# A change to a kernel

A Trainium2 kernel in raw Bass. Each change is traced through the code before it is run; then its result is given, and at the end why.

## The inputs

From the reference program:

~~~python
kernel_name = 'mk_decoder_preln_d2_seqx_r4_f2d535'
~~~

The reference program's inputs, by name, type and shape:

~~~text
x: float32 [8, 256, 256]
ctx_1024: float32 [8, 256, 256]
mask_SxS2_ik0: int32 [256, 256]
L0_attn_W_Q: float32 [256, 1024]
L0_attn_b_Q: float32 [1024]
L0_attn_W_K: float32 [256, 256]
L0_attn_b_K: float32 [256]
L0_attn_W_V: float32 [256, 256]
L0_attn_b_V: float32 [256]
L0_attn_sink_scalars: float32 [64]
L0_attn_v_nulls: float32 [4, 256]
L0_attn_W_O: float32 [4, 256, 256]
L0_attn_W_O_bias: float32 [4, 256]
L0_xattn_Wq: float32 [256, 256]
L0_xattn_bq: float32 [256]
L0_xattn_Wk: float32 [256, 256]
L0_xattn_bk: float32 [256]
L0_xattn_Wv: float32 [256, 256]
L0_xattn_bv: float32 [256]
L0_xattn_scale: float32 [1, 1, 256]
L0_ffn_Wq: float32 [16, 64, 256]
L0_ffn_Wk: float32 [16, 64, 256]
L0_ffn_Wv: float32 [8, 64, 256]
L0_ffn_Ws: float32 [16, 8, 256]
L0_ffn_Wd: float32 [16, 8, 256]
L0_ffn_Wo: float32 [8, 256, 64]
L1_attn_context: float32 [2, 512, 192]
L1_attn_Wq: float32 [256, 1024]
L1_attn_Wk: float32 [192, 1024]
L1_attn_Wv: float32 [192, 1024]
L1_attn_Wout: float32 [1024, 256]
L1_attn_bout: float32 [256]
L1_xattn_w_q: float32 [256, 1024]
L1_xattn_w_k: float32 [256, 1024]
L1_xattn_w_v: float32 [256, 1024]
L1_xattn_out_w: float32 [256, 1024]
L1_xattn_out_b: float32 [256]
L1_ffn_w_in: float32 [1024, 256]
L1_ffn_w_out: float32 [256, 512]
L1_ffn_w1: float32 [1024, 256]
L1_ffn_w2: float32 [8, 256, 512]
L1_ffn_wg: float32 [2, 256]
L1_ffn_we: float32 [8, 256]
L1_ffn_gb: float32 [2]
L1_ffn_eb: float32 [8]
~~~

## The kernel

This version passes the check below. Parts that the changes do not touch are left out, as marked.

~~~python
from contextlib import ExitStack
import itertools
import math
import numpy as np
import concourse.bass as bass
from concourse import mybir
F32 = mybir.dt.float32
I32 = mybir.dt.int32
F32R = mybir.dt.float32r
ALU = mybir.AluOpType
ACT = mybir.ActivationFunctionType
AX = mybir.AxisListType
P = 128
B, T, D = 8, 256, 256
TILES = B * T // P
TT = T // P
CC = D // P
LN_EPS = 1e-5
class Scope:
# ... lines 20 to 23 left out
    def sb(self, name, shape, dtype=F32):
        return self.stack.enter_context(self.nc.sbuf_tensor(f"{self.prefix}_{name}", shape, dtype))
    def sem(self, name):
        handle = Scope.semaphores.enter_context(self.nc.semaphore(f"{self.prefix}_{name}"))
        Scope.of_stage.append(handle)
        return handle
    def sems(self, name, n):
        return [self.sem(f"{name}{i}") for i in range(n)]
class Steps:
    def __init__(self, eng, sem, base=0, per=None):
        self.eng, self.sem, self.base, self.per, self.n = eng, sem, base, per, 0
# ... lines 35 to 37 left out
    def wait(self):
        self.eng.wait_ge(self.sem, self.base + self.n)
# ... lines 40 to 44 left out
def alone(eng, sem, value, passed):
    eng.wait_ge(sem, value)
    eng.sem_inc(passed, 1)
def chunked(w):
    return w.rearrange("(k p) n -> p k n", p=P)
def over_partitions(v, n):
    return v.rearrange("(a n) -> a n", a=1).to_broadcast([P, n])
HERE, AHEAD, OLD = "new", "ahead", "old"
def wait(eng, sem, value):
    if not isinstance(value, int) or value > 0:
        eng.wait_ge(sem, value)
def wait_alone(eng, sem, value, passed):
    if not isinstance(value, int) or value > 0:
        alone(eng, sem, value, passed)
# ... lines 59 to 69 left out
def split_product(pe, out, lhsT, rhs, start, stop):
    pe.matmul(out, lhsT[0], rhs[0], start=start, stop=False)
    pe.matmul(out, lhsT[0], rhs[1], start=False, stop=False)
    return pe.matmul(out, lhsT[1], rhs[0], start=False, stop=stop)
# ... lines 74 to 83 left out
        before = [run * len(range(r, TILES, LN_RING)) for r in range(LN_RING)]
# ... lines 85 to 95 left out
        block = stack.enter_context(nc.Block())
        @block.sync
        def _(sp):
            for dst, src in loads:
                sp.dma_start(dst, src).then_inc(loaded, 16)
        @block.vector
        def _(dve):
            step = Steps(dve, norm.own, run * (TILES + 3))
            step.did(dve.memset(eps[:], LN_EPS))
            for t in range(TILES):
                step.did(dve.bn_stats(stats[:, t, :], x_all[:, t, :]))
            step.wait()
            for t in range(TILES):
                ins = dve.bn_aggr(mean_var[:, t, :], stats[:, t, :])
            ins.then_inc(variance_ready, 1)
            dve.wait_ge(std_ready, run + 1)
            step.link(dve.reciprocal(rstd[:], std[:]))
            step.link(dve.scalar_tensor_tensor(shift[:], mean_var[:, :, 0], -1.0, rstd[:], ALU.mult, ALU.mult))
            for t in range(TILES):
                r, again = t % LN_RING, t // LN_RING
                wait(dve, transposed[r], before[r] + again)
                dve.tensor_scalar(xn[:, r, :], x_all[:, t, :], rstd[:, t:t + 1], shift[:, t:t + 1],
                                  ALU.mult, ALU.add).then_inc(normalised[r], 1)
        @block.tensor
        def _(pe):
            for t in range(TILES):
                r, again = t % LN_RING, t // LN_RING
                pe.wait_ge(normalised[r], before[r] + again + 1)
                wait(pe, copied[r], before[r] + again)
                for c in range(CC):
                    ins = pe.transpose(psT[:, r, c, :], xn[:, r, c * P:(c + 1) * P], ident[:])
                ins.then_inc(transposed[r], 1)
        @block.scalar
        def _(act):
            act.wait_ge(variance_ready, run + 1)
            act.activation(std[:], mean_var[:, :, 1], ACT.Sqrt, bias=eps[:, 0:1]).then_inc(std_ready, 1)
            for t in range(TILES):
                r, again = t % LN_RING, t // LN_RING
                act.wait_ge(transposed[r], before[r] + again + 1)
                act.activation(xnT_all[:, t // TT, :, t % TT * P:(t % TT + 1) * P], psT[:, r],
                               ACT.Copy).then_inc(copied[r], 1)
BR, NH, DH = 4, 16, 16
PAIRS_OF_HEADS, QUADS, SLOTS = NH // 2, NH // 4, 3
PAIR_RING = 4
COLS = T + P
# ... lines 141 to 168 left out
def attention0(nc, norm, x_all, xnT_all, ident, psum, a):
    with ExitStack() as stack:
        s = Scope(nc, stack, "a0")
        wq, wqs = s.sb("wq", [P, CC, BR * D]), s.sb("wqs", [P, CC, BR * D])
        wk, wks, wv = s.sb("wk", [P, CC, D]), s.sb("wks", [P, CC, D]), s.sb("wv", [P, CC, D])
        wo = s.sb("wo", [P, BR * CC, D])
# ... lines 175 to 184 left out
        bo = s.sb("bo", [P, BR, D])
# ... lines 186 to 196 left out
        ctx = s.sb("ctx", [P, BR * TT, NH, DH + 1])
        total = s.sb("total", [P, BR * TT, NH])
        ctxn = s.sb("ctxn", [P, TT, BR * NH, DH])
        ctxT = s.sb("ctxT", [P, TT, 8, P])
        psS = [psum[:, 2 * x:2 * x + 2, :].rearrange("p k n -> p (k n)") for x in range(SLOTS)]
        loaded, v_x_here = s.sem("loaded"), s.sem("v_x_here")
# ... lines 203 to 215 left out
        consts, passed, own = s.sem("consts"), s.sem("passed"), s.sem("own_setup")
        loads = [(wk[:], chunked(a["wk"])), (wks[:], chunked(a["wks"])), (wv[:], chunked(a["wv"])),
# ... lines 218 to 224 left out
        block = stack.enter_context(nc.Block())
        @block.sync
        def _(sp):
            with sp.Fori(0, B) as b:
                sp.wait_ge(v_done, b)
                sp.dma_start(xnT[:], xnT_all[:, bass.ds(b, 1), :, :]).then_inc(v_x_here, 16)
        @block.tensor
        def _(pe):
            pe.wait_ge(loaded, 16 * len(loads))
            def score_slot(bb, step, x):
# ... lines 235 to 241 left out
                rows = [slice(32 * (u % 8 // 2), 32 * (u % 8 // 2) + 32) for u in heads]
# ... lines 243 to 258 left out
            def sum_half(b, quad, half, bank):
# ... lines 260 to 266 left out
                for tile in range(TT):
                    for h4 in range(4):
                        branches = w[:, (2 * k + h4 % 2) % PAIR_RING, h4 // 2, 2 * half:2 * half + 2, :]
                        out = psum[VCOLS * h4:VCOLS * h4 + VCOLS, bank, :].rearrange("p (r t) -> p r t", r=2)
                        cols, to = (slice(0, T), out) if tile == 0 else (slice(T, COLS), out[:, :, P:T])
# ... lines 272 to 401 left out
        def _(pool):
# ... lines 403 to 408 left out
            def body(b, new, ahead, old):
                exists = {HERE: new, AHEAD: ahead, OLD: old}
                per_batch = PAIRS_OF_HEADS * SLOTS
                for step, x in itertools.product(range(PAIRS_OF_HEADS), range(EVEN_POINTS)):
# ... lines 413 to 460 left out
                    if old and (step, x) == (5, 0):
                        x_b = x_all[:, bass.ds((b - 1) * TT, TT), :]
                        pool.tensor_tensor(x_b, x_b, bo[:, 0:1, :].to_broadcast([P, TT, D]), ALU.add).then_inc(x_biased, 1)
            over_batches(pool, body)
        @block.vector
        def _(dve):
            dve.wait_ge(loaded, 16 * len(loads))
# ... lines 468 to 479 left out
            dve.tensor_scalar(bo[:, 0, :], bo[:, 0, :], 1.0 / BR, None, ALU.mult).then_inc(consts, 1)
# ... lines 481 to 531 left out
            def threshold(quad, head):
# ... lines 533 to 535 left out
                for r in range(BR):
                    part = w[:, (2 * k + pair) % PAIR_RING, h, r, :]
# ... lines 538 to 575 left out
def linear_attention(nc, norm, x_all, xnT_all, ident, psum, a):
    with ExitStack() as stack:
        s = Scope(nc, stack, "x0")
        wq, wk, wv = (s.sb(n, [P, CC, D]) for n in ("wq", "wk", "wv"))
# ... lines 580 to 584 left out
        xnT, ctxT = s.sb("xnT", [P, CC, T]), s.sb("ctxT", [P, CC, T])
# ... lines 586 to 593 left out
        loaded, x_here, ctx_here = s.sem("loaded"), s.sem("x_here"), s.sem("ctx_here")
        consts, own_setup, own_act, passed = s.sem("consts"), s.sem("own_setup"), s.sem("own_act"), s.sem("passed")
# ... lines 596 to 601 left out
        loads = [(wq[:], chunked(a["wq"])), (wk[:], chunked(a["wk"])), (wv[:], chunked(a["wv"])),
# ... lines 603 to 606 left out
        block = stack.enter_context(nc.Block())
        @block.sync
        def _(sp):
            with sp.Fori(0, B) as b:
                sp.wait_ge(projected, b * 3)
                sp.dma_start(xnT[:], xnT_all[:, bass.ds(b, 1), :, :]).then_inc(x_here, 16)
                sp.dma_start(ctxT[:], a["ctxT"][bass.ds(b * D, D), :].rearrange("(k p) n -> p k n", p=P))\
                  .then_inc(ctx_here, 16)
        @block.tensor
        def _(pe):
            pe.wait_ge(loaded, 16 * len(loads))
# ... lines 618 to 658 left out
        def _(act):
            act.wait_ge(consts, 1)
            step = Steps(act, own_act)
            act.preload_act_table_set("natural_log_exp_and_others")
            step.link(act.activation(scale_e[:], scale_e[:], ACT.Exp))
            step.link(act.activation(scale_e[:], scale_e[:], ACT.Ln, bias=1.0))
            act.preload_act_table_set("sqrt_and_others")
            def body(b, new, ahead, old):
                if new:
                    act.wait_ge(squared, b + 1)
                    act.wait_ge(cubed, b + 1)
                    for i in range(2 * TT):
                        ins = act.activation(f2[:, i, :], f3[:, i, :], ACT.Square, accum_out=norm6[:, i:i + 1])
                    ins.then_inc(sixth, 1)
                    act.wait_ge(ratio_ready, b + 1)
                    act.activation(factor[:], factor[:], ACT.Sqrt).then_inc(factor_ready, 1)
                    act.wait_ge(factor_ready, b + 1)
                    for i, done in ((TT, None), (TT + 1, k_scaled), (0, None), (1, q_scaled)):
                        ins = act.activation(f3[:, i, :], f3[:, i, :], ACT.Copy, scale=factor[:, i:i + 1])
                        if done:
                            ins.then_inc(done, 1)
                if ahead:
                    act.wait_ge(features_raw, b + 2)
                    for i in range(2 * TT):
                        ins = act.activation(f2[:, i, :], f[:, i, :], ACT.Square, accum_out=norm2[:, i:i + 1])
                    ins.then_inc(squared, 1)
            over_batches(act, body)
        @block.gpsimd
        def _(pool):
            def body(b, new, ahead, old):
                if old:
                    alone(pool, o_made, b, passed)
                    x_b = x_all[:, bass.ds((b - 1) * TT, TT), :]
                    pool.tensor_tensor(x_b, x_b, o[:], ALU.add).then_inc(x_added, 1)
            over_batches(pool, body)
        @block.vector
        def _(dve):
            dve.wait_ge(loaded, 16 * len(loads))
# ... lines 697 to 766 left out
def top2(dve, step, v, mask, work, red, rev, groups):
    wide = lambda r: r.unsqueeze(2).to_broadcast([P, groups, 8])
    eq, rest = work
    for rank in range(2):
        src = v if rank == 0 else rest
# ... lines 772 to 782 left out
SH, SDH, SE = 16, 64, 8
SG = SH * SE
# ... lines 785 to 788 left out
KO = SE * SDH // P
# ... lines 790 to 811 left out
def top2_rank(dve, step, rank, v, mask, work, red, rev, groups):
    wide = lambda r: r.unsqueeze(2).to_broadcast([P, groups, 8])
    eq, rest = work
    src = v if rank == 0 else rest
# ... lines 816 to 825 left out
def switch_attention(nc, norm, x_all, xnT_all, ident, psum, a, ended):
    with ExitStack() as stack:
        s = Scope(nc, stack, "f0")
        wg, wv = s.sb("wg", [P, CC, 2 * SG]), s.sb("wv", [P, CC, SE * SDH])
        wq, wk = s.sb("wq", [P, CC, SH * SDH]), s.sb("wk", [P, CC, SH * SDH])
        wo = s.sb("wo", [P, KO, D])
# ... lines 832 to 834 left out
        loaded = s.sem("loaded")
        loads = [(wg[:], chunked(a["wg"])), (wv[:], chunked(a["wv"])), (rev[:], over_partitions(a["rev"], 8)),
# ... lines 837 to 860 left out
        stored, blocks_here, picks_here, blank = (s.sem(n) for n in ("stored", "blocks_here", "picks_here", "blank"))
# ... lines 862 to 869 left out
        block = stack.enter_context(nc.Block())
# ... lines 871 to 874 left out
        def _(sp):
            sp.dma_start(xnT[:], xnT_all[:, 0]).then_inc(x_here, 16)
            def body(b, more):
                rows = bass.ds(b * T, T)
                sp.wait_ge(chosen, b + 1)
                wait(sp, mixed, b * MIXES)
                sp.dma_start(mix_rows[rows].rearrange("(t p) e h -> p t (e h)", p=P), mix[:].rearrange("p t e h -> p t (e h)"))\
                  .then_inc(stored, 16)
                sp.dma_start(pick_rows[rows].rearrange("(t p) m j e -> p t (m j e)", p=P), pick[:]).then_inc(stored, 16)
                sp.wait_ge(pv_taken, b * TT + TT)
                if more:
                    sp.dma_start(xnT[:], xnT_all[:, bass.ds(b + 1, 1), :, :]).then_inc(x_here, 16)
                sp.dma_start(pv_rows[rows].rearrange("(t p) e d -> p t (e d)", p=P), pv[:]).then_inc(stored, 16)
                sp.wait_ge(stored, b * 48 + 48)
                sp.wait_ge(blank, 2)
                sp.dma_start(pv_groups[:], pv_rows[rows].rearrange("(g k) e d -> (k e) g d", k=GROUP)).then_inc(blocks_here, 16)
                for k in range(GROUP):
                    sp.dma_start(mix_blocks[k * SE:(k + 1) * SE, :, k, :],
                                 mix_rows[rows].rearrange("(g k) e h -> k e g h", k=GROUP)[k]).then_inc(blocks_here, 16)
                wait(sp, u_ready, b * TT)
                for k in range(GROUP):
                    sp.dma_start(pick_blocks[k * SPAIRS:(k + 1) * SPAIRS, :, k, :, :].rearrange("p g j e -> p g (j e)"),
                                 pick_rows[rows].rearrange("(g k) m j e -> k m g (j e)", k=GROUP)[k]).then_inc(picks_here, 16)
            body(0, True)
            with sp.Fori(0, B - 2) as i:
                body(i + 1, True)
            body(B - 1, False)
        @block.gpsimd
        def _(pool):
            for sem in ended:
                pool.sem_clear(sem)
            pool.memset(mix_blocks[:], 0.0).then_inc(blank, 1)
            pool.memset(pick_blocks[:], 0.0).then_inc(blank, 1)
            def body(b, new, ahead, old):
                scaling = list(units(b, 1, new, old, SPAIRS))
                for p in range(SPAIRS):
                    if scaling[p]:
                        k, n = scaling[p]
                        alone(pool, inverted, n + 1, pool_passed)
                        for h in range(2):
                            for t in range(TT):
                                w = weights[:, k % WRING, h, t, :]
                                ins = pool.tensor_scalar(w, w, sums[:, k, h, t:t + 1], None, ALU.mult)
                        ins.then_inc(scaled, 1)
            over_batches(pool, body)
        @block.tensor
        def _(pe):
            pe.wait_ge(loaded, 16 * len(loads))
# ... lines 923 to 990 left out
            def body(b, new, ahead, old):
# ... lines 992 to 999 left out
                for p in range(SPAIRS):
                    n = b * SPAIRS + p
                    if new:
# ... lines 1003 to 1005 left out
                        for t in range(TT):
                            for h in range(2):
                                rows = slice(SDH * h, SDH * h + SDH)
                                ins = pe.matmul(psum[:, S0 + h, t * T:(t + 1) * T], qT[rows, p, t * P:(t + 1) * P],
                                                kT[rows, p, :], start=True, stop=True)
# ... lines 1011 to 1041 left out
        def _(act):
            def body(b, new, ahead, old):
                exists = {HERE: new, AHEAD: ahead, OLD: old}
                turning = list(units(b, 2, new, old, SPAIRS))
                for p in range(SPAIRS):
                    n = b * SPAIRS + p
                    def take(kind, i, when, bank):
                        bb = b + batch_of[when]
                        if kind == "qk":
                            act.wait_ge(qk_ready, bb * QK_ITEMS + i + 1)
                            m = i // 2
                            act.activation((qT, kT)[i % 2][:, 2 * m:2 * m + 2, :],
                                           psum[:, bank, :].rearrange("p (j t) -> p j t", j=2),
                                           ACT.Copy, scale=(SDH ** -0.5 if i % 2 == 0 else 1.0)).then_inc(qk_taken, 1)
                        elif kind == "pv":
                            act.wait_ge(pv_ready, bb * TT + i + 1)
                            wait(act, stored, bb * 48)
                            act.activation(pv[:, i, :], psum[:, bank, :], ACT.Copy).then_inc(pv_taken, 1)
# ... lines 1060 to 1075 left out
                    if turning[p]:
# ... lines 1077 to 1079 left out
                        act.activation(turned_w[:, k % 2].rearrange("p h j t -> p h (j t)"), psum[:, T0:T0 + 2, :],
                                       ACT.Copy).then_inc(turned_taken, 1)
# ... lines 1082 to 1086 left out
        def _(dve):
            dve.wait_ge(loaded, 16 * len(loads))
            STEPS = TOP2_STEPS + 2
            def body(b, new, ahead, old):
# ... lines 1091 to 1093 left out
                def take(kind, i, when, bank):
# ... lines 1095 to 1100 left out
                    elif kind == "mix":
                        dve.wait_ge(mixed, bb * MIXES + i + 1)
                        tokens = slice(2 * i * GROUP, 2 * i * GROUP + 2 * GROUP)
# ... lines 1104 to 1158 left out
AH, AD = 8, 128
KEYS, CTX = 1024, 192
KB = KEYS // P
SHARPEN = 1.5
A1_PAIRS = AH * B
QUARTER = KEYS // 4
STAT_RING = 8
# ... lines 1166 to 1181 stand in the diff
        q_made, q_high, q_low = s.sem("q_made"), s.sem("q_high"), s.sem("q_low")
# ... lines 1183 to 1198 stand in the diff
            def project_kv(n):
                h, i = n // B, n % B
                if n >= B:
                    wait(pe, out_taken, n - B - 1)
                    wait(pe, kv_low, n)
                elif n >= 4:
# ... lines 1205 to 1215 stand in the diff
                                            wv[0:rows, c, h * AD:(h + 1) * AD], start=(c == 0), stop=(c == 1))
                ins.then_inc(kv_made, 1)
            def project_q(n):
                h, b = n // B, n % B
                if n >= B:
                    pe.wait_ge(kv_low, B)
                    pe.wait_ge(q_low, n)
# ... lines 1223 to 1231 stand in the diff
                h, b = n // B, n % B
                pe.wait_ge(q_low, n + 1)
                if b == 0:
                    pe.wait_ge(kv_low, (h + 1) * B)
                if u < 2:
# ... lines 1237 to 1239 left out
                for half in range(2):
                    cols = slice(half * 512, (half + 1) * 512)
                    ins = split_product(pe, psum[:, 2 * t + half, :], [z[:, h % 2, b, t * P:(t + 1) * P] for z in qT],
                                        [z[:, h % 2, cols] for z in kT], True, True)
# ... lines 1244 to 1252 left out
            def values(n):
                h = n // B
                pe.wait_ge(low_taken, 4 * n + 4)
                pe.wait_ge(q_low, min(n + 2 + B, A1_PAIRS))
                wait(pe, oT_ready, n)
                for j in range(KB):
                    ins = split_product(pe, psum[:, 6, 0:T], [z[:, h % 2, j, :] for z in v],
                                        [z[:, n % 2, j, :] for z in turned_w], j == 0, j == KB - 1)
# ... lines 1261 to 1271 stand in the diff
                project_q(n)
            for n in range(A1_PAIRS + 2):
                here = n < A1_PAIRS
                if here:
                    scores(2 * n)
                if 1 <= n <= A1_PAIRS:
# ... lines 1278 to 1280 left out
                if n + B < A1_PAIRS:
                    project_q(n + B)
                if here:
                    scores(2 * n + 1)
                    turn(2 * n)
                if 1 <= n <= A1_PAIRS:
                    values(n - 1)
                if n + B < A1_PAIRS:
# ... lines 1289 to 1294 stand in the diff
                    act.wait_ge(scored if n % B == 0 else summed, (n // B - 1) * B * (2 if n % B == 0 else 1))
                to = kT[0][:, n // B % 2, n % B * QUARTER:(n % B + 1) * QUARTER] if n % B < 4 else \
                    v[0][:, n // B % 2, 2 * (n % B - 4):2 * (n % B - 4) + 2, :].rearrange("p j d -> p (j d)")
                act.activation(to, kv_bank(n), ACT.Copy).then_inc(kv_high, 1)
            def q_hi(n):
                act.wait_ge(q_made, n + 1)
                wait(act, scored, 2 * (n - 2 * B + 1))
                act.activation(qT[0][:, n // B % 2, n % B, :], q_bank(n), ACT.Copy, scale=SHARPEN * AD ** -0.5).then_inc(q_high, 1)
            def high(u, half):
                act.wait_ge(turned, 2 * u + half + 1)
                wait(act, summed, u // TT - 1)
                act.activation(turned_w[0][:, u // TT % 2, 4 * half:4 * half + 4, u % TT * P:(u % TT + 1) * P],
                               psum[:, 4 + half, :].rearrange("p (j t) -> p j t", t=P), ACT.Copy).then_inc(high_taken, 1)
            def exps(u):
                act.wait_ge(max_ready, u + 1)
                wait(act, turned, 2 * (u - 1))
                wait(act, inverted, u - STAT_RING + 1)
                act.activation(weights[u % 2][:], psum[:, 2 * (u % 2):2 * (u % 2) + 2, :].rearrange("p a n -> p (a n)"),
                               ACT.Exp, bias=negmax[:, u % STAT_RING:u % STAT_RING + 1],
                               accum_out=sums[:, u % STAT_RING:u % STAT_RING + 1]).then_inc(exp_done, 1)
# ... lines 1315 to 1322 stand in the diff
                here = n < A1_PAIRS
                if n >= 1:
                    for half in range(2):
                        high(2 * n - 1, half)
                if here:
                    exps(2 * n)
                if n + B < A1_PAIRS:
# ... lines 1330 to 1333 left out
                    exps(2 * n + 1)
                if n >= 1:
                    take_oT(n - 1)
                if n + B < A1_PAIRS:
                    kv_hi(n + B)
# ... lines 1339 to 1349 stand in the diff
                          [z[:, n // B % 2, 2 * (n % B - 4):2 * (n % B - 4) + 2, :].rearrange("p j d -> p (j d)") for z in v])
                dve.tensor_tensor(lo, kv_bank(n), hi.bitcast(F32), ALU.subtract).then_inc(kv_low, 1)
            def q_lo(n):
                dve.wait_ge(q_high, n + 1)
                hi, lo = (z[:, n // B % 2, n % B, :] for z in qT)
                dve.scalar_tensor_tensor(lo, q_bank(n), SHARPEN * AD ** -0.5, hi.bitcast(F32), ALU.mult, ALU.subtract)\
# ... lines 1356 to 1361 left out
            def low(u, half):
                dve.wait_ge(high_taken, 2 * u + half + 1)
                hi, lo = (z[:, u // TT % 2, 4 * half:4 * half + 4, u % TT * P:(u % TT + 1) * P] for z in turned_w)
                dve.tensor_tensor(lo, psum[:, 4 + half, :].rearrange("p (j t) -> p j t", t=P), hi.bitcast(F32), ALU.subtract)\
# ... lines 1366 to 1370 left out
            def add_out(n):
                b = n % B
                dve.wait_ge(out_made, n + 1)
                dve.wait_ge(inverted, 2 * n + 2)
                if n < B:
                    dve.wait_ge(x_biased, b + 1)
                for t in range(TT):
                    x_t = x_all[:, b * TT + t, :]
# ... lines 1379 to 1385 stand in the diff
                here = n < A1_PAIRS
                if here:
                    row_max(2 * n)
                if 1 <= n <= A1_PAIRS:
                    for half in range(2):
# ... lines 1391 to 1393 left out
                    add_out(n - 2)
                if n + B < A1_PAIRS:
                    q_lo(n + B)
                if here:
                    row_max(2 * n + 1)
# ... lines 1399 to 1404 stand in the diff
PAIRS = CH // 2
MASKED = -1e9
PAIR_BESIDE = {0: [("qk", 6, HERE), ("v", 0, HERE)], 1: [("qk", 7, HERE), ("v", 1, HERE)],
               2: [("qk", 0, AHEAD), ("qk", 1, AHEAD)], 3: [("out", 0, OLD), ("out", 1, OLD)],
               4: [("v", 2, HERE), ("v", 3, HERE)], 5: [("qk", 2, AHEAD)],
# ... lines 1410 to 1413 left out
def cross_attention1(nc, norm, x_all, xnT_all, ident, psum, a):
    with ExitStack() as stack:
        s = Scope(nc, stack, "x1")
        HD = CH * CD
# ... lines 1418 to 1420 left out
        halves = lambda name, shape: [s.sb(f"{name}_{part}", [P] + shape, F32R) for part in ("hi", "lo")]
        wq, wk, wv = (halves(n, [CC, HD]) for n in ("wq", "wk", "wv"))
        wo, bo = halves("wo", [HD // P, D]), s.sb("bo", [P, D])
        mask = s.sb("mask", [P, TT, T])
        xT, ctxT, ctx_raw = halves("xT", [CC, T]), halves("ctxT", [2, CC, T]), s.sb("ctx_raw", [P, CC, T])
        qT, kT = ([s.sb(f"{n}_{part}", [P, PAIRS, T], F32R) for part in ("hi", "lo")] for n in ("qT", "kT"))
# ... lines 1427 to 1432 left out
        oT = halves("oT", [PAIRS, T])
        loaded, ctx_here, own_setup, passed = (s.sem(n) for n in ("loaded", "ctx_here", "own_setup", "passed"))
        qk_ready, qk_high, qk_taken, v_ready, v_taken = (
            s.sem(n) for n in ("qk_ready", "qk_high", "qk_taken", "v_ready", "v_taken"))
        scored, maxed, max_ready, exp_done, inverted, scaled, turned, turned_taken, summed, oT_ready = (
            s.sem(n) for n in ("scored", "maxed", "max_ready", "exp_done", "inverted", "scaled", "turned",
                               "turned_taken", "summed", "oT_ready"))
        w_high, w_low, x_high, x_low, ctx_high, ctx_low, oT_high = (
            s.sem(n) for n in ("w_high", "w_low", "x_high", "x_low", "ctx_high", "ctx_low", "oT_high"))
# ... lines 1442 to 1445 left out
        loads = [(raw[0], chunked(a["wq"])), (raw[1], chunked(a["wk"])), (raw[2], chunked(a["wv"])), (raw[3], chunked(a["wo"])),
                 (bo[:], over_partitions(a["bo"], D)), (mask_i, chunked(a["mask"]))]
        normalise(nc, norm, x_all, xnT_all, ident, psum, loads, loaded)
        block = stack.enter_context(nc.Block())
# ... lines 1450 to 1456 left out
        def _(sp):
            for b in range(B):
                if b >= 1:
                    sp.wait_ge(ctx_low, b)
                sp.dma_start(ctx_raw[:], a["ctxT"][b * D:(b + 1) * D, :].rearrange("(k p) n -> p k n", p=P))\
                  .then_inc(ctx_here, 16)
        @block.tensor
        def _(pe):
            def beside_pair(b, kind, i, when, new, ahead, old):
                bb = b + batch_of[when]
                if kind == "qk":
# ... lines 1468 to 1472 left out
                    if i % 2:
                        pe.wait_ge(w_low, 2)
                        pe.wait_ge(ctx_low, bb + 1)
                    else:
                        pe.wait_ge(w_low, 1)
                        pe.wait_ge(x_low, bb + 1)
                    for j in range(2):
                        lo = (i // 2 * 2 + j) * P
                        for c in range(CC):
                            ins = split_product(pe, qk_bank(i)[:, j * T:(j + 1) * T], [z[:, c, lo:lo + P] for z in (wq, wk)[i % 2]],
                                                [z[:, bb % 2, c, :] for z in ctxT] if i % 2 else [z[:, c, :] for z in xT], c == 0, c == CC - 1)
                    ins.then_inc(qk_ready, 1)
                elif kind == "v":
# ... lines 1486 to 1497 left out
                    for c in range(CC):
                        ins = split_product(pe, v_bank(i), [z[:, bb % 2, c, t * P:(t + 1) * P] for z in ctxT],
                                            [z[:, c, half * HALF:(half + 1) * HALF] for z in wv], c == 0, c == CC - 1)
                    ins.then_inc(v_ready, 1)
                else:
                    if i == 0:
                        pe.wait_ge(w_low, 4)
                        pe.wait_ge(oT_ready, bb * PAIRS + PAIRS)
# ... lines 1506 to 1508 left out
                    for k in range(PAIRS):
                        ins = split_product(pe, out_bank(i), [z[:, k, i * P:(i + 1) * P] for z in oT],
                                            [z[:, k, :] for z in wo], k == 0, k == PAIRS - 1)
                    ins.then_inc(out_ready, 1)
            def body(b, new, ahead, old):
                exists = {HERE: new, AHEAD: ahead, OLD: old}
                turning, valuing = list(units(b, 2, new, old, PAIRS)), list(units(b, 3, new, old, PAIRS))
                for p in range(PAIRS):
                    n = b * PAIRS + p
                    if new:
# ... lines 1519 to 1521 left out
                        for t in range(TT):
                            for k, (l, r) in enumerate(((0, 0), (0, 1), (1, 0))):
                                for h in range(2):
                                    rows = slice(CD * h, CD * h + CD)
                                    ins = pe.matmul(psum[:, S0 + h, t * T:(t + 1) * T], qT[l][rows, p, t * P:(t + 1) * P],
                                                    kT[r][rows, p, :], start=(k == 0), stop=(k == 2))
# ... lines 1528 to 1542 left out
                    if valuing[p]:
# ... lines 1544 to 1547 left out
                        wait(pe, oT_ready, n)
# ... lines 1549 to 1556 left out
        def _(act):
            act.wait_ge(loaded, 16 * len(loads))
            def weights_high(w, n):
                act.activation(w[0][:], raw[n], ACT.Copy).then_inc(w_high, 1)
            def x_split(bb):
                wait(act, qk_ready, (bb - 1) * QK + 7)
                act.activation(xT[0][:], xnT_all[:, bb], ACT.Copy).then_inc(x_high, 1)
            def ctx_split(bb):
                act.wait_ge(ctx_here, bb * 16 + 16)
                wait(act, v_ready, (bb - 1) * V)
                act.activation(ctxT[0][:, bb % 2], ctx_raw[:], ACT.Copy).then_inc(ctx_high, 1)
            def body(b, new, ahead, old):
                exists = {HERE: new, AHEAD: ahead, OLD: old}
                turning = list(units(b, 2, new, old, PAIRS))
                for p in range(PAIRS):
                    n = b * PAIRS + p
                    if b == -1 and p == 0:
                        weights_high(wq, 0)
                    if b == -1 and p == 1:
                        weights_high(wk, 1)
                    if b == -1 and p in (3, 4):
                        weights_high(wv if p == 3 else wo, p - 1)
# ... lines 1579 to 1590 left out
                    for kind, i, when in PAIR_BESIDE[p]:
                        if exists[when] and kind == "qk":
                            bb, m = b + batch_of[when], i // 2
                            act.wait_ge(qk_ready, bb * QK + i + 1)
                            act.activation((qT, kT)[i % 2][0][:, 2 * m:2 * m + 2, :],
                                           qk_bank(i).rearrange("p (j t) -> p j t", j=2),
                                           ACT.Copy, scale=scale_of[i % 2]).then_inc(qk_high, 1)
                    if turning[p]:
# ... lines 1599 to 1601 left out
                        act.activation(turned_w[:, k % 2].rearrange("p h j t -> p h (j t)"), psum[:, T0:T0 + 2, :],
                                       ACT.Copy).then_inc(turned_taken, 1)
            each_batch(act, body)
        @block.gpsimd
        def _(pool):
            def body(b, new, ahead, old):
                scaling = list(units(b, 1, new, old, PAIRS))
                for p in range(PAIRS):
                    if scaling[p]:
                        k, n = scaling[p]
                        alone(pool, inverted, n + 1, pool_passed)
                        for h in range(2):
                            for t in range(TT):
                                w = weights[:, k % WRING, h, t, :]
                                ins = pool.tensor_scalar(w, w, sums[:, k, h, t:t + 1], None, ALU.mult)
                        ins.then_inc(scaled, 1)
                    if old and p == 1:
                        x_b = x_all[:, bass.ds((b - 1) * TT, TT), :]
                        pool.tensor_tensor(x_b, x_b, bo[:].unsqueeze(1).to_broadcast([P, TT, D]),
                                           ALU.add).then_inc(x_biased, 1)
            pool.wait_ge(loaded, 16 * len(loads))
            each_batch(pool, body)
        @block.vector
        def _(dve):
            dve.wait_ge(loaded, 16 * len(loads))
# ... lines 1627 to 1629 left out
            def weights_low(w, n):
                dve.wait_ge(w_high, n + 1)
                dve.tensor_tensor(w[1][:], raw[n], w[0][:].bitcast(F32), ALU.subtract).then_inc(w_low, 1)
            def x_rest(bb):
                dve.wait_ge(x_high, bb + 1)
                dve.tensor_tensor(xT[1][:], xnT_all[:, bb], xT[0][:].bitcast(F32), ALU.subtract).then_inc(x_low, 1)
            def ctx_rest(bb):
                dve.wait_ge(ctx_high, bb + 1)
                dve.tensor_tensor(ctxT[1][:, bb % 2], ctx_raw[:], ctxT[0][:, bb % 2].bitcast(F32), ALU.subtract).then_inc(ctx_low, 1)
            def body(b, new, ahead, old):
                exists = {HERE: new, AHEAD: ahead, OLD: old}
                inverting, finishing = list(units(b, 1, new, old, PAIRS)), list(units(b, 3, new, old, PAIRS))
                for p in range(PAIRS):
# ... lines 1643 to 1668 left out
                    for kind, i, when in PAIR_BESIDE[p]:
# ... lines 1670 to 1672 left out
                        if kind == "qk":
                            m = i // 2
                            dve.wait_ge(qk_high, bb * QK + i + 1)
                            hi, lo = (part[:, 2 * m:2 * m + 2, :] for part in (qT, kT)[i % 2])
                            dve.scalar_tensor_tensor(lo, qk_bank(i).rearrange("p (j t) -> p j t", j=2), scale_of[i % 2],
                                                     hi.bitcast(F32), ALU.mult, ALU.subtract).then_inc(qk_taken, 1)
# ... lines 1679 to 1688 left out
                    if finishing[p]:
# ... lines 1690 to 1693 left out
                        dve.tensor_copy(oT[0][:, k, :], psum[:, O0, 0:T]).then_inc(oT_high, 1)
                        dve.wait_ge(oT_high, n + 1)
                        dve.tensor_tensor(oT[1][:, k, :], psum[:, O0, 0:T], oT[0][:, k, :].bitcast(F32), ALU.subtract)\
                           .then_inc(oT_ready, 1)
# ... lines 1698 to 1700 left out
def experts(nc, norm, x_all, xnT_all, ident, psum, a):
    with ExitStack() as stack:
# ... lines 1703 to 1711 left out
        pair = lambda name, shape: tuple(s.sb(f"{name}_{part}", [P] + shape, F32R) for part in ("hi", "lo"))
# ... lines 1713 to 1728 left out
        loaded, x_here, projected, silu_done, hidden_taken = (
            s.sem(n) for n in ("loaded", "x_here", "projected", "silu_done", "hidden_taken"))
        gates_ready, shifted, exp_done, own = s.sem("gates_ready"), s.sem("shifted"), s.sem("exp_done"), s.sem("own")
        routed_ready, routed_taken = s.sem("routed_ready"), s.sem("routed_taken")
        loads = [(wg[:], chunked(a["wg"])), (w_in[:], chunked(a["w_in"])), (w1[:], chunked(a["w1"])),
# ... lines 1734 to 1736 left out
        block = stack.enter_context(nc.Block())
# ... lines 1738 to 1743 left out
        def _(sp):
            sp.wait_ge(low, 1)
            sp.dma_start(w2[:], chunked(a["w2"])[:, KH // 2:KH, :]).then_inc(loaded, 16)
            with sp.Fori(0, B) as b:
                sp.wait_ge(low, b * (1 + NHID))
                sp.dma_start(xnT[:], xnT_all[:, bass.ds(b, 1), :, :]).then_inc(x_here, 16)
        @block.tensor
        def _(pe):
            pe.wait_ge(loaded, 16 * len(loads))
            with pe.Fori(0, B) as b:
# ... lines 1754 to 1777 left out
                for t in range(TT):
                    for r in range(NR):
# ... lines 1780 to 1786 left out
                        for k in range(KH):
                            cols = slice(0, D) if r == 0 else slice((r - 1) * 512, r * 512)
# ... lines 1789 to 1793 left out
        def _(act):
            act.wait_ge(loaded, 16 * len(loads))
            def round_hidden(b, n):
                act.wait_ge(hidden_taken, b * NHID + n + 1)
                act.activation(hidden_hi[:, n // KH, n % KH, :], hidden[:, n % 4, :], ACT.Copy).then_inc(high, 1)
            for n, (w, (hi, lo)) in enumerate(split):
                if n == WS - 1:
                    act.wait_ge(loaded, 16 * (len(loads) + 1))
                act.activation(hi, w[:], ACT.Copy).then_inc(high, 1)
            with act.Fori(0, B) as b:
                act.wait_ge(x_here, b * 16 + 16)
                act.activation(xnT_hi[:], xnT[:], ACT.Copy).then_inc(high, 1)
                act.wait_ge(shifted, b + 1)
                act.activation(expd[:], logits[:], ACT.Exp).then_inc(exp_done, 1)
                for n in range(NHID):
                    act.wait_ge(projected, b * NHID + n + 1)
                    if n >= 2:
                        act.wait_ge(hidden_taken, b * NHID + n - 1)
                    act.activation(silu[:, n % 2, :], psum[:, 4 + n % 3, 0:T], ACT.Silu).then_inc(silu_done, 1)
                    if n >= 1:
                        round_hidden(b, n - 1)
                round_hidden(b, NHID - 1)
        @block.vector
        def _(dve):
            dve.wait_ge(loaded, 16 * len(loads))
            for n, (w, (hi, lo)) in enumerate(split):
                dve.wait_ge(high, n + 1)
                dve.tensor_tensor(lo, w[:], hi.bitcast(F32), ALU.subtract).then_inc(low, 1)
            with dve.Fori(0, B) as b:
                dve.wait_ge(high, x_split(b))
                dve.tensor_tensor(xnT_lo[:], xnT[:], xnT_hi[:].bitcast(F32), ALU.subtract).then_inc(low, 1)
# ... lines 1825 to 1835 left out
                dve.tensor_tensor(by_group(logits), by_group(logits),
                                  top[:, :, 1:1 + NGR].unsqueeze(3).to_broadcast([P, TT, NGR, PER_GROUP]),
                                  ALU.subtract).then_inc(shifted, 1)
                def hidden_rest(b, n):
                    dve.wait_ge(high, hidden_split(b, n))
                    dve.tensor_tensor(hidden_lo[:, n // KH, n % KH, :], hidden[:, n % 4, :],
                                      hidden_hi[:, n // KH, n % KH, :].bitcast(F32), ALU.subtract).then_inc(low, 1)
# ... lines 1843 to 1889 left out
def build(nc, inputs, out):
    with ExitStack() as stack:
# ... lines 1892 to 1894 left out
        xnT_all = s.sb("xnT_all", [P, B, CC, T])
        ident = s.sb("ident", [P, P])
        psum = stack.enter_context(nc.psum_tensor("psum", [P, 8, 512], F32))
# ... lines 1898 to 1901 left out
            def _(sp):
                sp.dma_start(ident[:], inputs["ident"]).then_inc(x_loaded, 16)
                sp.dma_start(x_all[:], inputs["x"].rearrange("b (t p) d -> p (b t) d", p=P)).then_inc(x_loaded, 16)
                sp.wait_ge(x_loaded, 32)
# ... lines 1906 to 1922 left out
            def _(sp):
                sp.dma_start(out.rearrange("b (t p) d -> p (b t) d", p=P), x_all[:]).then_inc(stored, 16)
                sp.wait_ge(stored, 16)
# ... lines 1926 to 1935 left out
def _layouts(n):
# ... lines 1937 to 1939 left out
    cols = {v: (np.arange(BR * NH)[:, None] * DH + p[None, :]).ravel() for v, p in (("", plain), ("s", swapped))}
# ... lines 1941 to 1991 left out
~~~

## The check

Each version is built for the chip and then run in the instruction-level simulator with its race detector on. The run must end, and the outputs must be finite and agree with the reference within bounds. A version can fail by a data race, a semaphore race, a deadlock, NaN or inf, wrong values, a read of memory that it has not written, or a refusal by the build. The simulator fills memory that was never written with NaN and refuses most reads of bytes that still belong to an earlier tile.

## Change 1, to the kernel above

~~~diff
--- before.py
+++ after.py
@@ -1166,16 +1166,18 @@
 def attention1(nc, norm, x_all, xnT_all, ident, psum, a):
     with ExitStack() as stack:
         s = Scope(nc, stack, "a1")
-        wq, wo = s.sb("wq", [P, CC, AH * AD]), s.sb("wo", [P, AH, D])
-        wk, wv = s.sb("wk", [P, 2, AH * AD]), s.sb("wv", [P, 2, AH * AD])
+        halves = lambda name, shape: [s.sb(f"{name}_{part}", [P] + shape, F32R) for part in ("hi", "lo")]
+        wraw, wparts = s.sb("wraw", [P, 2, 3, 2 * AD]), halves("wparts", [2, 3, 2 * AD])
+        wv = s.sb("wv", [P, 2, AH * AD])
         bo = s.sb("bo", [P, D])
-        ctxT = s.sb("ctxT", [P, 2, KEYS])
+        ctxT, ctx_parts = s.sb("ctxT", [P, 2, KEYS]), halves("ctx", [2, KEYS])
+        xT = halves("xT", [2, CC, T])
         kT = [s.sb(f"kT_{part}", [P, 2, KEYS], F32R) for part in ("hi", "lo")]
         v = [s.sb(f"v_{part}", [P, 2, KB, AD], F32R) for part in ("hi", "lo")]
         qT = [s.sb(f"qT_{part}", [P, 2, B, T], F32R) for part in ("hi", "lo")]
         weights = [s.sb(f"weights{i}", [P, KEYS]) for i in range(2)]
         turned_w = [s.sb(f"turned_w_{part}", [P, 2, KB, T], F32R) for part in ("hi", "lo")]
-        oT = s.sb("oT", [P, T])
+        oT = halves("oT", [T])
         negmax, sums, inv = s.sb("negmax", [P, STAT_RING]), s.sb("sums", [P, STAT_RING]), s.sb("inv", [P, STAT_RING])
         loaded, passed, x_biased = s.sem("loaded"), s.sem("passed"), s.sem("x_biased")
         kv_made, kv_high, kv_low = s.sem("kv_made"), s.sem("kv_high"), s.sem("kv_low")
@@ -1183,16 +1185,32 @@
         scored, max_ready, exp_done, inverted = s.sem("scored"), s.sem("max_ready"), s.sem("exp_done"), s.sem("inverted")
         turned, high_taken, low_taken = s.sem("turned"), s.sem("high_taken"), s.sem("low_taken")
         summed, oT_ready, out_made, out_taken = s.sem("summed"), s.sem("oT_ready"), s.sem("out_made"), s.sem("out_taken")
-        loads = []
-        for dst, src in ((ctxT, a["ctxT"]), (wk, a["wk"]), (wv, a["wv"])):
+        ctx_high, ctx_low, x_high, x_low, oT_high, blank = (
+            s.sem(n) for n in ("ctx_high", "ctx_low", "x_high", "x_low", "oT_high", "blank"))
+        in_high, in_low, in_here, wo_high, wo_low, wo_here = (
+            s.sem(n) for n in ("in_high", "in_low", "in_here", "wo_high", "wo_low", "wo_here"))
+        def in_loads(h):
+            cols, to = slice(h * AD, (h + 1) * AD), wraw[:, h % 2]
+            return [(to[:, 0].rearrange("p (c n) -> p c n", c=CC), chunked(a["wq"])[:, :, cols]),
+                    (to[:, 1, 0:AD], a["wk"][0:P, cols]), (wraw[0:CTX - P, h % 2, 1, AD:2 * AD], a["wk"][P:CTX, cols])]
+        loads = in_loads(0) + [(wraw[:, 0, 2], chunked(a["wo"])[:, 0, :])]
+        for dst, src in ((ctxT, a["ctxT"]), (wv, a["wv"])):
             loads += [(dst[:, 0, :], src[0:P, :]), (dst[0:CTX - P, 1, :], src[P:CTX, :])]
-        loads += [(wq[:], chunked(a["wq"])), (wo[:], chunked(a["wo"])), (bo[:], over_partitions(a["bo"], D))]
+        loads += in_loads(1) + [(wraw[:, 1, 2], chunked(a["wo"])[:, 1, :]), (bo[:], over_partitions(a["bo"], D))]
         normalise(nc, norm, x_all, xnT_all, ident, psum, loads, loaded)
         block = stack.enter_context(nc.Block())
         def kv_bank(n):
             return psum[:, 2 * n % 8, 0:T] if n < B else psum[:, 7, 0:T]
         def q_bank(n):
             return psum[:, (2 * n + 1) % 8, 0:T] if n < B else psum[:, 6, T:2 * T]
+        @block.sync
+        def _(sp):
+            for h in range(2, AH):
+                sp.wait_ge(in_low, h - 1)
+                for dst, src in in_loads(h):
+                    sp.dma_start(dst, src).then_inc(in_here, 16)
+                sp.wait_ge(wo_low, h - 1)
+                sp.dma_start(wraw[:, h % 2, 2], chunked(a["wo"])[:, h, :]).then_inc(wo_here, 16)
         @block.tensor
         def _(pe):
             pe.wait_ge(loaded, 16 * len(loads))
@@ -1205,11 +1223,14 @@
                     pe.wait_ge(kv_low, n - 3)
                 if n == B:
                     pe.wait_ge(q_low, B)
+                if i == 0:
+                    pe.wait_ge(in_low, h + 1)
+                    pe.wait_ge(ctx_low, 2)
                 for j in range(1 if i < 4 else 2):
                     for c, rows in enumerate((P, CTX - P)):
                         if i < 4:
-                            ins = pe.matmul(kv_bank(n), wk[0:rows, c, h * AD:(h + 1) * AD],
-                                            ctxT[0:rows, c, i * QUARTER:(i + 1) * QUARTER], start=(c == 0), stop=(c == 1))
+                            ins = split_product(pe, kv_bank(n), [z[0:rows, h % 2, 1, c * AD:(c + 1) * AD] for z in wparts],
+                                                [z[0:rows, c, i * QUARTER:(i + 1) * QUARTER] for z in ctx_parts], c == 0, c == 1)
                         else:
                             lo = (2 * (i - 4) + j) * P
                             ins = pe.matmul(kv_bank(n)[:, j * AD:(j + 1) * AD], ctxT[0:rows, c, lo:lo + P],
@@ -1223,9 +1244,11 @@
                     wait(pe, oT_ready, n - B - 1)
                 elif n >= 4:
                     pe.wait_ge(q_low, n - 3)
+                pe.wait_ge(in_low, h + 1)
+                pe.wait_ge(x_low, n + 1)
                 for c in range(CC):
-                    ins = pe.matmul(q_bank(n), wq[:, c, h * AD:(h + 1) * AD], xnT_all[:, b, c, :],
-                                    start=(c == 0), stop=(c == CC - 1))
+                    ins = split_product(pe, q_bank(n), [z[:, h % 2, 0, c * AD:(c + 1) * AD] for z in wparts],
+                                        [z[:, n % 2, c, :] for z in xT], c == 0, c == CC - 1)
                 ins.then_inc(q_made, 1)
             def scores(u):
                 n, t = u // TT, u % TT
@@ -1261,11 +1284,13 @@
                 ins.then_inc(summed, 1)
             def out(n):
                 h = n // B
+                pe.wait_ge(wo_low, h + 1)
                 pe.wait_ge(oT_ready, n + 1)
                 pe.wait_ge(kv_low, min(n + 2 + B, A1_PAIRS))
                 wait(pe, out_taken, n)
                 for t in range(TT):
-                    ins = pe.matmul(psum[:, 7, t * D:(t + 1) * D], oT[:, t * P:(t + 1) * P], wo[:, h, :], start=True, stop=True)
+                    ins = split_product(pe, psum[:, 7, t * D:(t + 1) * D], [z[:, t * P:(t + 1) * P] for z in oT],
+                                        [z[:, h % 2, 2, :] for z in wparts], True, True)
                 ins.then_inc(out_made, 1)
             for n in range(B):
                 project_kv(n)
@@ -1289,6 +1314,14 @@
                     project_kv(n + B)
         @block.scalar
         def _(act):
+            act.wait_ge(loaded, 16 * len(loads))
+            act.wait_ge(blank, 1)
+            act.activation(wparts[0][:, 0, 0:2, :], wraw[:, 0, 0:2, :], ACT.Copy).then_inc(in_high, 1)
+            for c, rows in enumerate((P, CTX - P)):
+                act.activation(ctx_parts[0][0:rows, c, :], ctxT[0:rows, c, :], ACT.Copy).then_inc(ctx_high, 1)
+            def x_hi(n):
+                wait(act, q_made, n - 1)
+                act.activation(xT[0][:, n % 2], xnT_all[:, n % B], ACT.Copy).then_inc(x_high, 1)
             def kv_hi(n):
                 act.wait_ge(kv_made, n + 1)
                 if n >= B and n % B in (0, 4):
@@ -1315,8 +1348,11 @@
             def take_oT(n):
                 act.wait_ge(summed, n + 1)
                 wait(act, out_made, n)
-                act.activation(oT[:], psum[:, 6, 0:T], ACT.Copy).then_inc(oT_ready, 1)
+                act.activation(oT[0][:], psum[:, 6, 0:T], ACT.Copy).then_inc(oT_high, 1)
+            x_hi(0)
             for n in range(B):
+                if n + 1 < B:
+                    x_hi(n + 1)
                 kv_hi(n)
                 q_hi(n)
             for n in range(A1_PAIRS + 1):
@@ -1339,11 +1375,64 @@
         @block.gpsimd
         def _(pool):
             alone(pool, loaded, 16 * len(loads), passed)
+            for par in range(2):
+                ins = pool.memset(wraw[CTX - P:P, par, 1, AD:2 * AD], 0.0)
+            ins.then_inc(blank, 1)
+            alone(pool, blank, 1, passed)
+            def split_in(h):
+                wait_alone(pool, kv_made, (h - 1) * B, passed)
+                wait_alone(pool, q_made, (h - 1) * B, passed)
+                wait_alone(pool, in_here, 16 * 3 * (h - 1), passed)
+                hi, lo = (z[:, h % 2, 0:2, :] for z in wparts)
+                pool.tensor_copy(hi, wraw[:, h % 2, 0:2, :]).then_inc(in_high, 1)
+                alone(pool, in_high, h + 1, passed)
+                pool.tensor_tensor(lo, wraw[:, h % 2, 0:2, :], hi.bitcast(F32), ALU.subtract).then_inc(in_low, 1)
+            def split_wo(h):
+                wait_alone(pool, out_made, (h - 1) * B, passed)
+                wait_alone(pool, wo_here, 16 * (h - 1), passed)
+                hi, lo = (z[:, h % 2, 2, :] for z in wparts)
+                pool.tensor_copy(hi, wraw[:, h % 2, 2, :]).then_inc(wo_high, 1)
+                alone(pool, wo_high, h + 1, passed)
+                pool.tensor_tensor(lo, wraw[:, h % 2, 2, :], hi.bitcast(F32), ALU.subtract).then_inc(wo_low, 1)
+            def split_x(n):
+                alone(pool, x_low, n, passed)
+                alone(pool, q_made, n - 1, passed)
+                hi, lo = (z[:, n % 2] for z in xT)
+                pool.tensor_copy(hi, xnT_all[:, n % B]).then_inc(x_high, 1)
+                alone(pool, x_high, n + 1, passed)
+                pool.tensor_tensor(lo, xnT_all[:, n % B], hi.bitcast(F32), ALU.subtract).then_inc(x_low, 1)
+            alone(pool, in_low, 1, passed)
+            split_in(1)
+            split_wo(0)
             for b in range(B):
                 x_b = x_all[:, b * TT:(b + 1) * TT, :]
                 pool.tensor_tensor(x_b, x_b, bo[:].unsqueeze(1).to_broadcast([P, TT, D]), ALU.add).then_inc(x_biased, 1)
+                if b == 2:
+                    split_x(B)
+            split_wo(1)
+            for n in range(A1_PAIRS):
+                h = n // B
+                if n % B == 3 and 1 <= h < AH - 1:
+                    split_wo(h + 1)
+                if n % B == 4 and h + 2 < AH:
+                    split_in(h + 2)
+                if n + 1 + B < A1_PAIRS:
+                    split_x(n + 1 + B)
         @block.vector
         def _(dve):
+            dve.wait_ge(in_high, 1)
+            dve.tensor_tensor(wparts[1][:, 0, 0:2, :], wraw[:, 0, 0:2, :], wparts[0][:, 0, 0:2, :].bitcast(F32),
+                              ALU.subtract).then_inc(in_low, 1)
+            for c, rows in enumerate((P, CTX - P)):
+                dve.wait_ge(ctx_high, c + 1)
+                dve.tensor_tensor(ctx_parts[1][0:rows, c, :], ctxT[0:rows, c, :], ctx_parts[0][0:rows, c, :].bitcast(F32),
+                                  ALU.subtract).then_inc(ctx_low, 1)
+            def x_rest(n):
+                dve.wait_ge(x_high, n + 1)
+                dve.tensor_tensor(xT[1][:, n % 2], xnT_all[:, n % B], xT[0][:, n % 2].bitcast(F32), ALU.subtract).then_inc(x_low, 1)
+            def take_oT(n):
+                dve.wait_ge(oT_high, n + 1)
+                dve.tensor_tensor(oT[1][:], psum[:, 6, 0:T], oT[0][:].bitcast(F32), ALU.subtract).then_inc(oT_ready, 1)
             def kv_lo(n):
                 dve.wait_ge(kv_high, n + 1)
                 hi, lo = ([z[:, n // B % 2, n % B * QUARTER:(n % B + 1) * QUARTER] for z in kT] if n % B < 4 else
@@ -1379,7 +1468,10 @@
                     i = (2 * n + t) % STAT_RING
                     ins = dve.scalar_tensor_tensor(x_t, psum[:, 7, t * D:(t + 1) * D], inv[:, i:i + 1], x_t, ALU.mult, ALU.add)
                 ins.then_inc(out_taken, 1)
+            x_rest(0)
             for n in range(B):
+                if n + 1 < B:
+                    x_rest(n + 1)
                 kv_lo(n)
                 q_lo(n)
             for n in range(A1_PAIRS + 2):
@@ -1399,6 +1491,8 @@
                     for half in range(2):
                         low(2 * n, half)
                     invert(2 * n)
+                if 1 <= n <= A1_PAIRS:
+                    take_oT(n - 1)
                 if n + B < A1_PAIRS:
                     kv_lo(n + B)
 CH, CD = 16, 64
~~~

### Trace

1. The diff in order, all inside `attention1`.
 - Buffers: `wq`, `wk`, `wo` go. New are `wraw`, `wparts` (hi, lo), `ctx_parts`, `xT` (two slots), and `oT` becomes two halves.
 - Semaphores: `ctx_*`, `x_*`, `oT_high`, `blank`, `in_*`, `wo_*`, twelve in all.
 - Loads: heads 0 and 1 go into `wraw` parities 0 and 1; a new sync block loads heads 2 to 7 on `in_here` and `wo_here`.
 - PE: K, Q and output products become `split_product`, with waits on `in_low`, `ctx_low`, `x_low`, `wo_low`.
 - ACT: splits head 0, ctx, x; `take_oT` signals `oT_high`.
 - Pool: memset of pad rows, `split_in`, `split_wo`, `split_x`.
 - DVE: low parts, and `take_oT` reading bank 6.

2. Space. Added per partition: wraw 6144, wparts 12288, ctx_parts 16384, xT 8192, oT 2048, total 45056 bytes. Removed: 3 x 8192 + 1024 = 25600. Growth is 19456 bytes. The `a1` buffers now come to about 165 KiB; `x_all` and `xnT_all` add 32 KiB. The norm buffers' declarations are left out, so the exact total cannot be formed. The Trainium skill gives about 208 KiB usable on trn2, so printed lines show no overflow.

3. Is every byte of `wraw` written before the split reads it? `in_loads(0)` fills kind 0 with 2 x 128 columns, kind 1 columns 0:128 on all rows, and columns 128:256 on rows 0:64. Rows 64:128 there come from `pool.memset(wraw[CTX - P:P, par, 1, AD:2 * AD], 0.0)`. ACT waits for `loaded` and `blank`; Pool waits with `alone(pool, blank, 1, passed)`. Kind 2 is loaded for both parities. Later loads never touch the pad rows, so the zeros persist. Closed.

4. `ctx_parts` chunk 1 is written on rows 0:64 only. The product reads `z[0:rows, c, ...]` with rows 64 for c = 1. PE waits for `ctx_low` 2 at i == 0. Nothing unwritten is read.

5. `in_high` and `in_low` have two producers. ACT makes in_high 1; DVE waits 1 and makes in_low 1; Pool runs `alone(pool, in_low, 1, passed)` before `split_in(1)`. Pool's increments to 2 follow in a chain, so those counts are unambiguous.

6. `x_high` and `x_low`: ACT and DVE make counts 1 to 8, then Pool's `split_x(8)` waits `alone(pool, x_low, n, passed)` with n = 8. Slot reuse: `split_x(8)` waits q_made 7, and slot 0's last reader is `project_q(6)`, the seventh. For n = 20, q_made 19 covers `project_q(18)`. The last, 63, comes from loop n = 54. ACT's `wait(act, q_made, n - 1)` has the same arithmetic. Ordered.

7. Deadlock trial. `project_q(16)` at PE trip 8 needs in_low 3, made by `split_in(2)` at Pool trip 4, which needs kv_made 8 and q_made 8, both from the prologue. Before that Pool has done up to `split_x(12)`, which needs q_made 11, from PE trip 2. `split_wo(2)` at Pool trip 11 needs out_made 8; Pool by then has supplied `split_x(19)`, enough for PE's trips through 11. `split_wo(7)` falls at trip 51. No cycle shows.

8. Bank 6 has a new reader. ACT copies `psum[:, 6, 0:T]`, then DVE waits `oT_high` n+1 and reads it, so the two do not overlap. `values(n)` and `project_q(n + B)` wait on `oT_ready`, now incremented by DVE's read, the last one. ACT's write to `oT[0]` waits `out_made` n, and DVE follows through `oT_high`. `values(n-1)` waits q_low n+1+B, so the q half of bank 6 has been taken already. Closed.

9. Weight slot reuse. `split_in(h)` waits kv_made and q_made (h-1)*B before overwriting the parity of head h-2; `split_wo(h)` waits out_made (h-1)*B. For h = 2 that is 8, all users of head 0. The sync engine overwrites `wraw` for h = 2 after in_low 1, which follows ACT's read through in_high and DVE's own read. Safe for the data being overwritten.

10. Is the arrival of the new weights identified by its count? Sync runs, for h = 2: `sp.wait_ge(in_low, 1)`, three DMAs each adding 16 to `in_here`, `sp.wait_ge(wo_low, 1)`, one DMA on `wo_here`. For h = 3: `sp.wait_ge(in_low, 2)`, three more DMAs on the same `in_here`. What supplies in_low 2? `split_in(1)`, whose waits are kv_made 0, q_made 0 and in_here 0; `wait_alone` skips all three. wo_low 1 is `split_wo(0)`, likewise free of DMA waits. So head 3's three DMAs may issue while head 2's three are still moving.

11. The consumer is `split_in(2)`: `wait_alone(pool, in_here, 48, passed)`. Six DMAs can post 96 increments, none ordered between the heads. The Trainium skill says completion is not FIFO per issuing engine, and warns that two DMAs in flight sharing one semaphore let increments of the later one fill the count for the earlier. Count 48 can therefore be met partly by head 3. Could another line order it? Sync never waits on `in_here`, and the only waiter that would hold head 3 back is `split_in(2)` itself, which gates in_low 3 and hence only head 4. It stays open.

12. `wo_here` repeats it: head 2's DMA issues at wo_low 1 and head 3's at wo_low 2, made by `split_wo(1)` with no DMA wait. `split_wo(2)` then waits 16, which either can supply. From head 4 on, `in_low` h-1 implies the head h-2 arrival count was seen, but head h-1 can still be in flight beside head h, so the pattern recurs.

13. Weighing. Buffer reuse, bank order, initial contents and progress close on printed lines. The shared counts `in_here` and `wo_here` do not: two heads' loads are permitted in flight together from the first trip of the sync loop, and the wait for the first head can be met by the second's increments. A stale weight read is the consequence on some schedules, but the ambiguous wait exists on every one. The forecast is a semaphore race, at `split_in(2)`'s wait for 48.

Verdict before the run: it fails with a semaphore race (chance of passing: 13 in 100).

### Result

The version failed with a semaphore race.

~~~text
SemaphoreRace: Pool (I-14965) waits for semaphore $241 a1_in_here >= 48, which can be met by SP (I-7115) (incremented it to 16), SP (I-7116) (incremented it to 32), SP (I-7117) (incremented it to 48) and also by SP (I-7121) (incremented it to 64), SP (I-7122) (incremented it to 80), SP (I-7123) (incremented it to 96): on hardware the wait may pass after either.
~~~

## Trying a fix

Steps 10 and 11 found this: Pool's wait for `a1_in_here` >= 48 can be met by SP I-7121 to I-7123 (head 3) instead of I-7115 to I-7117 (head 2). SP must wait out earlier arrivals before issuing more; `wo_here` (step 12) needs the same, without added semaphores.

~~~diff
--- before.py
+++ after.py
@@ -1208,7 +1208,9 @@
             for h in range(2, AH):
                 sp.wait_ge(in_low, h - 1)
+                wait(sp, in_here, 16 * 3 * (h - 2))
                 for dst, src in in_loads(h):
                     sp.dma_start(dst, src).then_inc(in_here, 16)
                 sp.wait_ge(wo_low, h - 1)
+                wait(sp, wo_here, 16 * (h - 2))
                 sp.dma_start(wraw[:, h % 2, 2], chunked(a["wo"])[:, h, :]).then_inc(wo_here, 16)
         @block.tensor
~~~

Head 3's loads now issue after SP has seen 48 on `in_here` and 16 on `wo_here`, so every later increment follows the ones that Pool counts; the same holds through head 7. For head 2 both values are 0 and `wait` skips them. The new waits depend only on DMAs already issued, so they add no cycle. Space and semaphore totals stay unchanged. The remaining risk is a second fault in the rest of change 1 or in left-out lines. Chance of passing: 85 in 100.

The patched version passed the check.

The pass bears out both waits together: the `wo_here` wait was not tested alone, and the patched version was not run on a chip. "Head 3's loads" is too wide: its three input loads wait for 48 only, its `wo` load for 16 too. The fault is cured: each later increment now comes after the increments that Pool's wait counts. The patch gives up the overlap between two heads' input loads, or their `wo` loads; arrival semaphores per slot would keep it.

## Why change 1 failed

The rule comes from the DMA page of the Trainium skill: two DMAs in flight sharing one semaphore can let a wait pass before the earlier one has landed. Before the change, `wq`, `wk` and `wo` were loaded whole, and PE waited for the full `16 * len(loads)` on `loaded`. With change 1 unpatched, a chip could split stale or partly loaded `wraw` bytes (not run).

The trace in hindsight. The forecast was right. Steps 10 and 11 decided it, and both hold. Step 12's second fault, on `wo_here`, is not named in the message; the patched version mends it as well. Its pass settles, in the build and the simulator, the doubts on space, progress, pad rows and bank 6, since it differs from the failing version only by two waits of SP. Step 2's total lacked the left-out norm buffers, and step 7 had no printed call of `out`.

To carry over. When successive DMA loads add to one running semaphore, check that each later load's increments are ordered after the wait for the earlier count, or after the increments which that wait counts.
